# A change to a kernel

A Trainium2 kernel in Tile for eight cores. Each change is traced through the code before it is run; then its result is given, and at the end why.

## The inputs

From the reference program:

~~~python
kernel_name = 'mk_metaformer_d1_conv_nchw384_r2_16ce35'
~~~

The reference program's inputs, by name, type and shape, before any split over the cores:

~~~text
x: bfloat16 [16, 192, 32, 32]
L0_conv_temperature: bfloat16 [8, 1, 1]
L0_conv_qkv_w: bfloat16 [576, 192]
L0_conv_qkv_b: bfloat16 [576]
L0_conv_proj_w: bfloat16 [192, 192]
L0_conv_proj_b: bfloat16 [192]
L0_ffn_gate_w: bfloat16 [192, 4]
L0_ffn_gate_b: bfloat16 [4]
L0_ffn_w1: bfloat16 [4, 192, 768]
L0_ffn_b1: bfloat16 [4, 768]
L0_ffn_w2: bfloat16 [4, 768, 192]
L0_ffn_b2: bfloat16 [4, 192]
~~~

## The kernel

This version passes the check below. Parts that the changes do not touch are left out, as marked.

~~~python
import math
from concourse import bass, mybir
from concourse.masks import make_identity
BF = mybir.dt.bfloat16
F32 = mybir.dt.float32
I32 = mybir.dt.int32
ACT = mybir.ActivationFunctionType
OP = mybir.AluOpType
AX = mybir.AxisListType
ET = mybir.EngineType
def input_shard_spec():
    return {"x": (("core_a", "core_b", "hbm"), None, None, None)}
def kernel(tc, ins, outs):
    nc = tc.nc
    out = outs[0]
    x = ins["x"]
    p = "L0_conv_"
    f = "L0_ffn_"
    PE, DVE, SC, POOL, SP = nc.tensor, nc.vector, nc.scalar, nc.gpsimd, nc.sync
    with (
        tc.sbuf_pool(name="const", bufs=1) as cp,
        tc.sbuf_pool(name="work", bufs=2) as wk,
        tc.sbuf_pool(name="small", bufs=4) as sm,
        tc.sbuf_pool(name="probs", bufs=6) as pp,
        tc.psum_pool(name="ps_s", bufs=3) as ps_s,
        tc.psum_pool(name="ps_o", bufs=1) as ps_o,
        tc.psum_pool(name="ps_m", bufs=1) as ps_m,
        tc.manual_schedule(engines={ET.PE, ET.Activation, ET.DVE, ET.Pool}),
    ):
        SC.preload_act_table(ACT.Abs_reciprocal_sqrt)
        xs = [cp.tile([96, 2, 1024], BF, name=f"x{b}") for b in range(2)]
        xv = [x[b].rearrange("(t p) h w -> p t (h w)", p=96) for b in range(2)]
        wq = cp.tile([96, 6, 192], BF, name="wq")
# ... lines 34 to 38 left out
        braw = cp.tile([128, 2], BF, name="braw")
        DVE.memset(braw[:], 0.0)
        traw = cp.tile([128, 1], BF, name="traw")
# ... lines 42 to 48 left out
        temp1 = cp.tile([128, 8], BF, name="temp1")
# ... lines 50 to 53 left out
        qkvb = cp.tile([128, 384], BF, name="qkvb")
        SP.dma_start(out=qkvb[:], in_=ins[p + "qkv_b"][0:384].unsqueeze(0).broadcast_to([128, 384]))
        SP.dma_start(out=xs[1][:], in_=xv[1])
        wp = cp.tile([96, 2, 192], BF, name="wp")
        SP.dma_start(out=wp[:], in_=ins[p + "proj_w"].rearrange("(t p) c -> p t c", p=96))
        ident = cp.tile([128, 128], BF, name="ident")
        wTp = cp.tile([96, 2, 2, 4, 32], BF, name="wTp")
        blk = cp.tile([128, 128], BF, name="blk")
        ones = cp.tile([96, 96], BF, name="ones")
        eps6 = cp.tile([96, 1], F32, name="eps6")
# ... lines 64 to 66 left out
        DVE.memset(wTp[:], 0.0)
        POOL.memset(blk[:], 0.0)
        for h in range(4):
            POOL.memset(blk[32 * h : 32 * h + 24, 32 * h : 32 * h + 32], 1.0)
        id24 = ident[:].rearrange("p (h d) -> p h d", d=32)[:, :, 24:25]
        POOL.tensor_copy(blk[:].rearrange("p (h d) -> p h d", d=32)[:, :, 24:25], id24)
        state = {"due": 0, "set": [], "more": 0, "bank": "m", "sent": -1}
        def mis(shape, dt, name):
            if state["bank"] == "s":
                return ps_s.tile(shape, dt, name=name, tag="s")
            return ps_m.tile(shape, dt, name=name, tag="m")
        def rsqrt(dst, src, shape, tag):
            y0 = sm.tile(shape, F32, name="y0", tag=tag + "y0", bufs=1)
            a = sm.tile(shape, F32, name="ra", tag=tag + "ra", bufs=1)
            y1 = sm.tile(shape, F32, name="y1", tag=tag + "y1", bufs=1)
            def guess():
                DVE.tensor_scalar(y0[:].bitcast(I32), src.bitcast(I32), -0.5, float(0x5F3759DF), OP.mult, OP.add)
            def it(cur, nxt):
                DVE.scalar_tensor_tensor(a[:], cur, -0.5, cur, OP.mult, OP.mult)
                DVE.tensor_tensor(a[:], a[:], src, OP.mult)
                DVE.scalar_tensor_tensor(nxt, a[:], 1.5, cur, OP.add, OP.mult)
            return [lambda: (guess(), it(y0[:], y1[:])), lambda: it(y1[:], dst)]
        warm = cp.tile([128, 512], BF, name="warm")
        DVE.memset(warm[:], 0.0)
        wps = ps_o.tile([128, 512], F32, name="wps", tag="o")
        for i in range(8):
            PE.matmul(wps[:], warm[:, 0:128], warm[:], start=i == 0, stop=i == 7)
        def busy(n):
            for _ in range(n):
                PE.matmul(wps[:], warm[:, 0:128], warm[:], start=True, stop=True)
        wsum = sm.tile([96, 6], F32, name="wsum", bufs=1)
        wmean = sm.tile([96, 6], F32, name="wmean", bufs=1)
        wc = cp.tile([96, 6, 192], BF, name="wc")
        wT = cp.tile([96, 2, 576], BF, name="wT")
        def centre(ts, t0, n):
            DVE.tensor_reduce(wsum[:, t0 : t0 + n], wq[:, t0 : t0 + n, :], AX.X, OP.add)
            DVE.tensor_scalar(wmean[:, t0 : t0 + n], wsum[:, t0 : t0 + n], 1.0 / 192, None, OP.mult)
            for t in ts:
                DVE.tensor_scalar(wc[:, t, :], wq[:, t, :], wmean[:, t : t + 1], None, OP.subtract)
        centre((0, 2), 0, 4)
        psA = ps_m.tile([96, 2, 2, 96], BF, name="psA", tag="m")
# ... lines 108 to 110 left out
        xsq = cp.tile([96, 2, 1024], BF, name="xsq0", tag="hT1")
        xn = cp.tile([96, 2, 1024], BF, name="xn", tag="hT0")
# ... lines 113 to 119 left out
        for hf in range(2):
            sl = slice(hf * 512, hf * 512 + 512)
            s = ps_s.tile([96, 2, 512], F32, name="lnps", tag="s")
# ... lines 123 to 127 left out
        m2 = [wk.tile([96, 512], F32, name="m2", tag="uqb") for _ in range(2)]
        var = [wk.tile([96, 512], F32, name="var", tag="urn") for _ in range(2)]
        rstd0 = [wk.tile([96, 512], BF, name="rstd0", tag="osb") for _ in range(2)]
        m24 = cp.tile([128, 1], F32, name="m24")
        DVE.tensor_reduce(m24[:], id24, AX.XY, OP.add)
        tv = cp.tile([128, 1], F32, name="tv")
        DVE.tensor_copy(tv[:], traw[:])
        bv2 = cp.tile([128, 2], F32, name="bv2")
        DVE.tensor_copy(bv2[:], braw[:])
        na = cp.tile([128, 1], F32, name="na")
        DVE.scalar_tensor_tensor(na[:], tv[:], -1.0, tv[:], OP.mult, OP.min)
        tm = cp.tile([128, 1], F32, name="tm")
        DVE.tensor_scalar(tm[:], tv[:], -1.0, 1.0, OP.mult, OP.add)
        bqo = cp.tile([128, 1], F32, name="bqo")
        bsq = cp.tile([128, 2], F32, name="bsq")
        tq = cp.tile([128, 1], F32, name="tq")
# ... lines 144 to 146 left out
        tempf = cp.tile([128, 8], F32, name="tempf")
        DVE.tensor_copy(tempf[:], temp1[:])
        tabs = cp.tile([128, 8], F32, name="tabs")
        DVE.scalar_tensor_tensor(tabs[:], tempf[:], -1.0, tempf[:], OP.mult, OP.max)
        tneg = cp.tile([128, 8], F32, name="tneg")
        DVE.tensor_scalar(tneg[:], tabs[:], -1.0, None, OP.mult)
        tflag = cp.tile([1, 2], F32, name="tflag")
        DVE.tensor_reduce(tflag[:, 0:1], tabs[0:1, :], AX.X, OP.max)
        tflagi = cp.tile([1, 1], I32, name="tflagi")
# ... lines 156 to 163 left out
        m24n = cp.tile([128, 1], F32, name="m24n")
# ... lines 165 to 179 left out
        qkT = [cp.tile([128, 4, 1024], BF, name=f"qkT{b}") for b in range(2)]
        def unit_a(w, hf):
            sl = slice(hf * 512, hf * 512 + 512)
            s = ps_s.tile([128, 2, 512], F32, name="un", tag="s")
# ... lines 184 to 191 left out
            sq = wk.tile([128, 512], BF, name="usq", tag="usq")
            SC.activation(sq[:], s[:, 0, :], ACT.Square, bias=bsq[:, w : w + 1])
            qb = wk.tile([128, 512], F32, name="uqb", tag="uqb")
# ... lines 195 to 199 left out
        def unit_b(w, hf, u):
            s, sq, qb = u
            sl = slice(hf * 512, hf * 512 + 512)
            PE.matmul(s[:, 1, :], blk[:], sq[:], start=True, stop=True)
            rn = wk.tile([128, 512], F32, name="urn", tag="urn")
            SC.activation(rn[:], s[:, 1, :], ACT.Abs_reciprocal_sqrt)
            DVE.scalar_tensor_tensor(qkT[0][:, 2 * w, sl], rn[:], 1e12, qb[:], OP.min, OP.mult)
        def wt_prep(ts, dst):
            ps = ps_m.tile([96, 2, 2, 96], BF, name="wps", tag="m")
            for cc in range(2):
                for i, t in enumerate(ts):
                    PE.transpose(ps[:, cc, i, :], wc[:, t, cc * 96 : (cc + 1) * 96], ident[0:96, 0:96])
            for cc in range(2):
                DVE.tensor_copy(dst(cc), ps[:, cc, :, :])
# ... lines 214 to 229 left out
        va = [cp.tile([128, 8, 8, 32], BF, name=f"va{b}") for b in range(2)]
        for b in range(2):
            POOL.memset(va[b][:, :, :, 24:32], 0.0)
            POOL.memset(va[b][:, :, :, 24:25], 1.0)
        qkn = cp.tile([128, 8, 4, 4, 32], BF, name="qkn")
        POOL.memset(qkn[:, :, :, :, 24:32], 0.0)
        POOL.memset(qkn[:, :, 2:4, :, 24:25], 1.0)
        sel4 = cp.tile([128, 4], BF, name="sel4")
        POOL.tensor_copy(sel4[:].unsqueeze(2), id24)
        gwa = cp.tile([128, 4], BF, name="gwa")
        gwb = cp.tile([128, 4], BF, name="gwb")
        gwr = cp.tile([128, 4], BF, name="gwr")
        POOL.memset(gwb[:], 0.0)
        SP.dma_start(out=gwa[:], in_=ins[f + "gate_w"][0:128, :])
        SP.dma_start(out=gwb[0:63, :], in_=ins[f + "gate_w"][128:191, :])
        SP.dma_start(out=gwr[:], in_=ins[f + "gate_w"][191:192, :].broadcast_to([128, 4]))
        w1x = cp.tile([128, 3, 4, 3, 128], BF, name="w1x")
        wrow = cp.tile([128, 4, 768], BF, name="wrow", tag="every0")
# ... lines 248 to 250 left out
        for e in range(4):
            for u in range(2):
                for i in range(3):
                    r = (64, 0)[i] if u == 1 and i < 2 else 64 * i
                    n = 63 if i == 2 else 64
                    SP.dma_start(
                        out=w1x[64 * u : 64 * u + n, i, e, :, :],
# ... lines 258 to 261 left out
        pb = cp.tile([128, 192], BF, name="pb")
        POOL.memset(pb[:], 0.0)
        SP.dma_start(out=pb[24:25, :], in_=ins[p + "proj_b"][:].unsqueeze(0))
        bv = cp.tile([128, 2, 128], BF, name="bv")
        POOL.memset(bv[:], 0.0)
        for g in range(2):
            for h in range(4):
                o = 384 + g * 96 + h * 24
                SP.dma_start(
                    out=bv[32 * h : 32 * h + 24, g, 24:25], in_=ins[p + "qkv_b"][o : o + 24].unsqueeze(1)
                )
        w2 = cp.tile([128, 4, 6, 192], BF, name="w2")
        for e in range(4):
            SP.dma_start(out=w2[:, e, :, :], in_=ins[f + "w2"][e].rearrange("(k p) c -> p k c", p=128))
        b2b = cp.tile([16, 4, 192], BF, name="b2b")
        POOL.memset(b2b[:], 0.0)
        for t in range(4):
            SP.dma_start(out=b2b[4 * t : 4 * t + 4, t, :], in_=ins[f + "b2"][:, :])
        aT = [cp.tile([128, 2, 512], BF, name=f"aT{k}") for k in range(2)]
        yt = cp.tile([128, 4, 384], BF, name="yt")
        POOL.memset(yt[:, :, 319:320], 1.0)
        POOL.memset(yt[:, :, 383:384], 1.0)
        yT = [cp.tile([128, 3, 512], BF, name="yT0")]
        x1 = [cp.tile([128, 4, 192], F32, name=f"x1_{k}", tag=f"x1_{k % 3}") for k in range(4)]
        hT = {}
        gat = [cp.tile([128, 4, 4], F32, name=f"gat{k}") for k in range(4)]
        pw = cp.tile([128, 2, 192], BF, name="pw")
        gws = {}
        def prep_wt(ts, g):
            def go():
                for t in ts:
                    if t % 2:
                        DVE.tensor_scalar(wc[:, t, :], wq[:, t, :], wmean[:, t : t + 1], None, OP.subtract)
                ps = mis([96, 2, 2, 96], BF, "wps")
                for cc in range(2):
                    for i, t in enumerate(ts):
                        PE.transpose(ps[:, cc, i, :], wc[:, t, cc * 96 : (cc + 1) * 96], ident[0:96, 0:96])
                for cc in range(2):
                    dst = wT[:, cc, 0:384].rearrange("p (w g o) -> p w g o", w=2, g=2)[:, :, g, :]
                    DVE.tensor_copy(dst, ps[:, cc, :, :])
            return go
        def prep_offsets():
            for t in range(8):
                POOL.tensor_copy(qkn[:, t, 0:2, :, 24], tneg[:].rearrange("p (g h) -> p g h", g=2))
        def prep_proj():
            wpp = cp.tile([96, 2, 8, 32], BF, name="wpp")
            POOL.memset(wpp[:], 0.0)
            DVE.tensor_copy(wpp[:, :, :, 0:24], wp[:].rearrange("p t (h d) -> p t h d", d=24))
            ps = mis([128, 2, 192], BF, "wps")
# ... lines 311 to 316 left out
                    )
            DVE.tensor_copy(pw[:], ps[:])
        def prep_bias():
            ps = mis([128, 192], F32, "wps")
            for g in range(2):
                PE.matmul(ps[:], bv[:, g, :], pw[:, g, :], start=g == 0, stop=g == 1)
            t = sm.tile([128, 192], F32, name="pbt", bufs=1)
            DVE.tensor_tensor(t[:], ps[:], pb[:], OP.add)
            DVE.tensor_tensor(pw[:, 0, :], pw[:, 0, :], t[:], OP.add)
        def prep_w1(e, u, i, eng):
            wr = wrow[:, e, :].rearrange("p (j u q) -> p u j q", u=2, q=128)
            sl = slice(64 * u, 64 * u + (63 if i == 2 else 64))
            eng.tensor_tensor(w1x[sl, i, e, :, :], w1x[sl, i, e, :, :], wr[sl, u, :, :], OP.subtract)
        def prep_gates():
            ga = sm.tile([128, 4], F32, name="ga", bufs=1)
            DVE.tensor_tensor(ga[:], gwa[:], gwr[:], OP.subtract)
            hi = cp.tile([128, 4], BF, name="gahi")
            DVE.tensor_copy(hi[:], ga[:])
            lo = cp.tile([128, 4], BF, name="galo")
            DVE.tensor_tensor(lo[:], ga[:], hi[:], OP.subtract)
            gb = sm.tile([64, 4], F32, name="gb", bufs=1)
            DVE.tensor_tensor(gb[:], gwb[0:64, :], gwr[0:64, :], OP.subtract)
            bb = cp.tile([128, 4], BF, name="gbb")
            DVE.memset(bb[:], 0.0)
            DVE.tensor_copy(bb[0:64, :], gb[:])
            gl = cp.tile([64, 4], BF, name="gblo")
# ... lines 343 to 345 left out
            zr = cp.tile([1, 4], BF, name="gbz")
# ... lines 347 to 349 left out
        class Qk:
            def __init__(self, b):
                self.b = b
                self.qk = cp.tile([128, 8, 4, 96], BF, name=f"qk{b}", tag="qk")
                self.n2 = cp.tile([128, 4, 8, 4], F32, name=f"n2{b}", tag="n2")
                self.rn = cp.tile([128, 4, 8, 4], F32, name=f"rn{b}", tag="rn")
                self.rstd = cp.tile([128, 8], F32, name=f"rstd{b}", tag="rstd")
                self.red = []
            def square(self):
                self.x2 = cp.tile([96, 2, 1024], BF, name=f"xsq{self.b}", tag="hT1")
                for h in range(2):
                    sl = slice(h * 512, (h + 1) * 512)
                    POOL.tensor_tensor(self.x2[:, :, sl], xs[1][:, :, sl], xs[1][:, :, sl], OP.mult)
            def stats(self):
                ps = mis([128, 8, 4], F32, "stps")
                for t in range(8):
                    sl = slice(t * 128, (t + 1) * 128)
                    for cc in range(2):
                        PE.matmul(ps[:, t, 0:2], xs[1][:, cc, sl], ones[:, 0:2], start=cc == 0, stop=cc == 1)
                    for cc in range(2):
                        PE.matmul(ps[:, t, 2:4], self.x2[:, cc, sl], ones[:, 0:2], start=cc == 0, stop=cc == 1)
                self.st = sm.tile([128, 8, 4], F32, name="stsb", bufs=1)
                DVE.tensor_copy(self.st[:], ps[:])
            def stats_items(self):
                v2 = sm.tile([128, 8], F32, name="v2")
                def go():
                    mu = sm.tile([128, 8], F32, name="mu", bufs=1)
                    DVE.tensor_scalar(mu[:], self.st[:, :, 0], 1.0 / 192, None, OP.mult)
                    mu2 = sm.tile([128, 8], F32, name="mu2", bufs=1)
                    DVE.tensor_tensor(mu2[:], mu[:], mu[:], OP.mult)
                    vr = sm.tile([128, 8], F32, name="vr", bufs=1)
                    DVE.scalar_tensor_tensor(vr[:], self.st[:, :, 2], 1.0 / 192, mu2[:], OP.mult, OP.subtract)
                    DVE.tensor_scalar(v2[:], vr[:], 0.0, 1e-6, OP.max, OP.add)
                return [go] + rsqrt(self.rstd[:], v2[:], [128, 8], "st")
            def part(self, ts, runs, gs):
# ... lines 385 to 401 left out
                for j, t in enumerate(ts):
# ... lines 403 to 409 left out
                    sqt = wk.tile([128, n, 96], BF, name="sqt", tag="sqt", bufs=4)
                    DVE.tensor_tensor(sqt[:], dst, dst, OP.mult)
                    self.red.append((t, gs, sqt))
            def reduce(self, left=0):
                while len(self.red) > left:
                    t, gs, sqt = self.red.pop(0)
                    DVE.tensor_reduce(
                        self.n2[:, gs, t, :], sqt[:].rearrange("p g (h d) -> p g h d", d=24), AX.X, OP.add
                    )
            def norm_items(self, gs):
                n = len(range(4)[gs])
                nn = sm.tile([128, n, 8, 4], F32, name="nn", tag=f"nn{n}", bufs=1)
                rs = self.rs = sm.tile([128, n, 8, 4], F32, name="rs", tag=f"rs{n}", bufs=1)
                def floor():
                    self.reduce()
                    DVE.tensor_scalar(nn[:], self.n2[:, gs, :, :], 1e-24, None, OP.max)
                def fin():
                    for i, g in enumerate(range(4)[gs]):
                        if g < 2:
                            tb = tempf[:, 4 * g : 4 * g + 4].unsqueeze(1).broadcast_to([128, 8, 4])
                            DVE.tensor_tensor(rs[:, i, :, :], rs[:, i, :, :], tb, OP.mult)
                return [floor] + rsqrt(rs[:], nn[:], [128, n, 8, 4], f"nr{n}") + [fin]
            def scale(self, t, gs, eng):
                for i, g in enumerate(range(4)[gs]):
                    eng.tensor_tensor(
                        qkn[:, t, g, :, 0:24],
                        self.qk[:, t, g, :].rearrange("p (h d) -> p h d", d=24),
                        self.rs[:, i, t, :].unsqueeze(2).broadcast_to([128, 4, 24]),
                        OP.mult,
                    )
            def trans(self, j, gs):
                n = len(range(4)[gs])
                ps = mis([128, n, 512], BF, "tps")
                for i, g in enumerate(range(4)[gs]):
                    for t in range(4):
                        PE.transpose(
                            ps[:, i, t * 128 : (t + 1) * 128],
                            qkn[:, j * 4 + t, g, :, :].rearrange("p h d -> p (h d)"),
                            ident[:],
                        )
                DVE.tensor_copy(qkT[self.b][:, gs, j * 512 : (j + 1) * 512], ps[:])
            def v(self, ts):
# ... lines 452 to 462 left out
                for j, t in enumerate(ts):
                    i = ps[:, j, :].rearrange("p (h d) -> p h d", d=24)
                    DVE.tensor_scalar(va[1][:, t, :, 0:24], i, self.rstd[:, t : t + 1], None, OP.mult)
            def job(self, runs, gs, trs, per):
                n = len(range(4)[gs])
                its = []
                for t in range(0, 8, per):
                    def go(ts=tuple(range(t, t + per))):
                        self.part(ts, runs, gs)
                        self.reduce(2)
                    its.append((96 * n * per, -9, go, 1.35))
                for fn, us in zip(self.norm_items(gs), (1.1, 0.9, 0.7, 0.2)):
                    its.append((0, -2, fn, us))
                for j in range(2):
                    for t in (j * 4 + 1, j * 4, j * 4 + 3, j * 4 + 2):
                        us = 0.2 if t % 2 else 0.17 * n
                        its.append((0, -2, lambda t=t: self.scale(t, gs, POOL if t % 2 else DVE), us))
                    tr = []
                    for i, tr_ in enumerate(trs):
                        gap = 0.3 * n if i == 0 else -2
                        tr.append((512 * len(range(4)[tr_]), gap, lambda j=j, tr_=tr_: self.trans(j, tr_), 0.6))
                    if j == 1:
                        tr.append((0, -9, lambda: setattr(self, "done", True), 0.0))
                    its.append((0, -9, lambda tr=tr: (end.update(tr=end["part"]), qs["tr"].extend(tr)), 0.0))
                return its
        mx = cp.tile([128, 8, 8], F32, name="mx")
        mxb = cp.tile([128, 8, 8], BF, name="mxb")
        def fallback(b, gs, nts):
            with tc.If(flag != 0):
                for g in gs:
                    for hh in range(4):
                        h = 4 * g + hh
                        r = slice(32 * hh, 32 * hh + 24)
                        for nt in nts:
                            ps = ps_s.tile([128, 2, 512], F32, name="mps", tag="s")
                            for m in range(2):
                                PE.matmul(
                                    ps[:, m, :],
                                    qkT[b][r, g, nt * 128 : (nt + 1) * 128],
                                    qkT[b][r, 2 + g, m * 512 : (m + 1) * 512],
                                    start=True,
                                    stop=True,
                                )
                            DVE.tensor_reduce(mx[:, h, nt : nt + 1], ps[:], AX.XY, OP.max)
                            DVE.tensor_scalar(mxb[:, h, nt : nt + 1], mx[:, h, nt : nt + 1], -1.0, None, OP.mult)
                for g in gs:
                    for nt in nts:
                        sl = slice(nt * 128, (nt + 1) * 128)
                        em = wk.tile([128, 4, 32], BF, name="emx", tag="usq")
                        DVE.memset(em[:], 0.0)
                        DVE.tensor_copy(em[:, :, 24], mxb[:, 4 * g : 4 * g + 4, nt])
                        ps = ps_s.tile([128, 128], F32, name="eps", tag="s")
                        PE.matmul(ps[:], em[:].rearrange("p h d -> p (h d)"), ident[:], start=True, stop=True)
                        DVE.scalar_tensor_tensor(
                            qkT[b][:, g, sl], qkT[b][:, g, sl], m24n[:, 0:1], ps[:], OP.mult, OP.add
                        )
        back, pend, now_seq = [], [], [0]
        qs = {key: [] for key in ("v0", "prep", "tr", "proj", "norm", "gate", "stat", "part", "v", "ffn2")}
        end = {key: 0.0 for key in qs}
        fs = {"T": 0.0, "D": 0.0, "cols": 0, "tol": 0.2}
        KEEP = (800, 800)
        def dve(us):
            us *= 1.0 if now_seq[0] < 3 else 0.9
            fs["D"] = max(fs["D"], fs["T"]) + us
            return fs["D"]
        def head(key):
            lst = qs[key]
            return lst[0] if lst and end[key] + lst[0][1] <= fs["T"] + fs["tol"] else None
        def run(key):
            c, gap, fn, us = qs[key].pop(0)
            if us:
                end[key] = dve(us)
            fn()
        def free_items(ahead=1.0):
            for key in qs:
                while head(key) and head(key)[0] == 0 and (fs["D"] - fs["T"] < ahead or head(key)[3] == 0):
                    run(key)
        def pick(keys=None):
            for key in keys or qs:
                it = head(key)
                if it and it[0] and (key != "ffn2" or fs["D"] - fs["T"] < 2.2):
                    fs["cols"] += it[0]
                    run(key)
                    return True
            return False
        def slot(two=False, base=0.9, least=1.9, keys=None):
            fs["cols"] = 0
            if back:
                back.pop(0)()
            pick(keys)
            if two:
                state["bank"] = "s"
                pick()
                state["bank"] = "m"
            free_items(1.6 if now_seq[0] < 3 else 3.2)
            fs["T"] += max(least, base + fs["cols"] / 1700)
        def keep(dst):
            while fs["cols"] < KEEP[now_seq[0] < 4]:
                n = min(512, KEEP[now_seq[0] < 4] - fs["cols"])
                PE.matmul(dst[:, 0:n], warm[:, 0:128], warm[:, 0:n], start=True, stop=True, skip_group_check=True)
                fs["cols"] += n
        def burn(n):
            ps = ps_s.tile([128, 512], F32, name="dps", tag="s")
            for _ in range(n):
                PE.matmul(ps[:], warm[:, 0:128], warm[:], start=True, stop=True, skip_group_check=True)
        banks_all = ["m", "s", "s", "s"]
        def wide(n=1, keys=None):
            for _ in range(n):
                banks_all.append(banks_all.pop(0))
                state["bank"] = banks_all[-1]
                fs["cols"] = 0
                if now_seq[0] > 3:
                    fs["tol"] = 0.1
                    free_items(2.0)
                if not pick(keys):
                    fs["T"] += 0.3
                state["bank"] = "m"
                if now_seq[0] < 4:
                    free_items(2.0)
                else:
                    fs["tol"] = 0.7
                fs["T"] += fs["cols"] / 1700
        def left(keys):
            return [it for key in keys for it in qs[key] if it[0]]
        def finish(keys):
            while any(qs[key] for key in keys):
                wide(1, keys)
        def pv(st, mt, pts):
            blk, b, g, o, done = st
            if mt == 0:
                o = st[3] = ps_o.tile([128, 512], F32, name="o", tag="o")
            n = blk[2] * 128
            w = 4 // blk[2]
            for u in range(w):
                for h in range(4):
                    PE.matmul(
                        o[32 * h : 32 * h + 32, 0:n],
                        va[b][:, mt + u, g * 4 + h, :],
                        pts[h // 2][:, h % 2, u * n : u * n + n],
                        start=mt + u == 0,
                        stop=mt + u == 7,
                        skip_group_check=True,
                    )
            if mt + w == 8:
                osb = wk.tile([128, 512], BF, name="osb", tag="osb")
                DVE.tensor_copy(osb[:, 0:n], o[:, 0:n])
                done(osb)
        def flush(n=1):
            while pend and n:
                pv(*pend.pop(0))
                n -= 1
        def quad(b, blk, g, mt, st):
            s_, t0, nt = blk
            q0 = (s_ % 2) * 512 + t0 * 128
            n = nt * 128
            tiles = [ps_s.tile([128, 2, 512], F32, name="s", tag="s") for _ in range(2)]
            keep(tiles[0][:, 0, :])
            for u in range(4 // nt):
                for j in range(2):
                    for hp in (1, 0):
                        r = slice(32 * (2 * hp + j), 32 * (2 * hp + j) + 25)
                        PE.matmul(
                            tiles[hp][:, j, u * n : u * n + n],
                            qkT[b][r, 2 + g, (mt + u) * 128 : (mt + u + 1) * 128],
                            qkT[b][r, g, q0 : q0 + n],
                            start=True,
                            stop=True,
                            skip_group_check=True,
                        )
            pts = []
            for hp in range(2):
                pt = pp.tile([128, 2, 512], BF, name="pt", tag="pt")
                SC.activation(pt[:], tiles[hp][:], ACT.Exp)
                pts.append(pt)
            two = now_seq[0] >= 4 and (len(left(("norm", "proj", "gate"))) > 1 or len(left(("ffn2",))) > 5)
            if now_seq[0] >= 8:
                two = two or len(left(("norm", "proj", "gate", "ffn2"))) > 8 - 4 * (now_seq[0] - 8) - mt // 2
            if state["due"]:
                two = len(left(state["set"])) + state["more"] > state["due"]
                state["due"] -= 1
            if len(pend) >= 2:
                flush()
            pend.append((st, mt, pts))
            slot(two)
            if mt == 0 and len(pend) == 2 and now_seq[0] >= 3:
                flush()
        def norm_items(blk, g, osb):
# ... lines 650 to 652 left out
            def den():
                ps = mis([128, 4 * nt], F32, "dnps")
                for nt_ in range(nt):
                    PE.matmul(
                        ps[:, nt_ * 4 : nt_ * 4 + 4],
                        osb[:, nt_ * 128 : (nt_ + 1) * 128],
                        sel4[:],
                        start=True,
                        stop=True,
                    )
                r = sm.tile([128, 16], F32, name="rden", bufs=2)
                DVE.reciprocal(r[:, 0 : 4 * nt], ps[:])
                rb = cell["r"] = wk.tile([128, 16, 32], BF, name="rdenb", tag="rdenb")
# ... lines 666 to 668 left out
            def mul():
                ps = mis([128, n], F32, "bcps")
                for t in range(nt):
                    PE.matmul(
                        ps[:, t * 128 : (t + 1) * 128],
                        cell["r"][:, t * 4 : t * 4 + 4, :].rearrange("p h d -> p (h d)"),
                        ident[:],
                        start=True,
                        stop=True,
                    )
                DVE.tensor_tensor(aT[s_ % 2][:, g, c0 : c0 + n], osb[:, 0:n], ps[:], OP.mult)
            return [(100, 0.1, den, 0.55), (128 * nt, 0.1, mul, 0.15 * nt)]
        def proj_items(blk):
            s_, t0, nt = blk
            b, nh = s_ // 2, s_ % 2
            id_ = f"{s_}{t0}"
            mv = cp.tile([128, nt, 2], F32, name=f"mv{id_}", tag=f"mv{nt}")
            rs = cp.tile([128, nt], F32, name=f"rsn{id_}", tag=f"rsn{nt}")
            a, y, xr = aT[s_ % 2], yt, x1[s_]
            def proj(t):
# ... lines 689 to 707 left out
                for j in range(2):
                    st = sm.tile([128, 6], F32, name="st")
                    DVE.bn_stats(st[:], xr[:, t0 + t + j, :])
                    DVE.bn_aggr(mv[:, t + j, :], st[:])
            ve = sm.tile([128, nt], F32, name="ve", tag=f"ve{nt}")
            def var_eps():
                DVE.tensor_scalar(ve[:], mv[:, :, 1], 1e-5, None, OP.add)
            def norm(t):
                eng = DVE
                for c0, d0, n in ((0, 0, 128), (128, 256, 63)):
                    eng.tensor_scalar(
                        y[:, t0 + t, d0 : d0 + n],
                        xr[:, t0 + t, c0 : c0 + n],
                        mv[:, t, 0:1],
                        rs[:, t : t + 1],
                        OP.subtract,
                        OP.mult,
                    )
            def dup(t):
                t2 = slice(t0 + t, t0 + t + 2)
                eng = DVE if blk == (3, 2, 2) else POOL
                eng.tensor_copy(y[:, t2, 128:192], y[:, t2, 64:128])
                eng.tensor_copy(y[:, t2, 192:256], y[:, t2, 0:64])
                eng.tensor_copy(y[:, t2, 320:383], y[:, t2, 256:319])
            def tr(c0, n):
                ps = mis([128, n, nt * 128], BF, "trps")
                for cc in range(n):
                    for t in range(nt):
                        PE.transpose(
                            ps[:, cc, t * 128 : (t + 1) * 128],
                            y[:, t0 + t, (c0 + cc) * 128 : (c0 + cc + 1) * 128],
                            ident[:],
                        )
                DVE.tensor_copy(yT[s_ % 2][:, c0 : c0 + n, t0 * 128 : (t0 + nt) * 128], ps[:])
# ... lines 742 to 753 left out
        def gate_items(blk):
# ... lines 755 to 758 left out
            def tmp(shape, name):
                return sm.tile(shape, F32, name=name, tag=f"{name}{nt}", bufs=2)
            def gates():
                ps = mis(b3, F32, "gps")
                for t in range(nt):
                    sl = slice((t0 + t) * 128, (t0 + t + 1) * 128)
                    PE.matmul(ps[:, t, :], yT[s_ % 2][:, 0, sl], gws["a"][:], start=True, stop=False)
                    PE.matmul(ps[:, t, :], yT[s_ % 2][:, 0, sl], gws["al"][:], start=False, stop=False)
                    PE.matmul(ps[:, t, :], yT[s_ % 2][:, 2, sl], gws["b"][:], start=False, stop=True)
                gs = cell["s"] = tmp(b3, "gs")
                DVE.tensor_copy(gs[:], ps[:])
            def g1():
                gs = cell["s"]
                m1 = tmp([128, nt], "m1")
                DVE.tensor_reduce(m1[:], gs[:], AX.X, OP.max)
                sc = cell["c"] = tmp(b3, "sc")
                DVE.tensor_tensor(sc[:], gs[:], m1[:].unsqueeze(2).broadcast_to(b3), OP.subtract)
            def tanh():
                th = cell["th"] = tmp(b3, "th")
                SC.activation(th[:], cell["c"][:], ACT.Tanh, scale=0.5)
            def ex():
                th = cell["th"]
                a = tmp(b3, "exa")
                DVE.tensor_scalar(a[:], th[:], -1.0, 1.0, OP.mult, OP.add)
                r = tmp(b3, "exr")
                DVE.reciprocal(r[:], a[:])
                e = cell["e"] = tmp(b3, "ex")
                DVE.scalar_tensor_tensor(e[:], th[:], 1.0, r[:], OP.add, OP.mult)
            def g1b():
                sc = cell["c"]
                s2 = tmp(b3, "s2")
                DVE.tensor_scalar(s2[:], sc[:], 0.0, -3.0e38, OP.is_ge, OP.mult)
                s3 = tmp(b3, "s3")
                DVE.tensor_tensor(s3[:], s2[:], sc[:], OP.add)
                m2_ = tmp([128, nt], "m2_")
                DVE.tensor_reduce(m2_[:], s3[:], AX.X, OP.max)
                mk = tmp(b3, "mk")
                DVE.tensor_tensor(mk[:], sc[:], m2_[:].unsqueeze(2).broadcast_to(b3), OP.is_ge)
                cell["k"] = mk
            def g2():
                ex, mk = cell["e"], cell["k"]
                em = tmp(b3, "em")
                DVE.tensor_tensor(em[:], mk[:], ex[:], OP.mult)
                se = tmp([128, nt], "se")
                DVE.tensor_reduce(se[:], ex[:], AX.X, OP.add)
                cell["m"], cell["d"] = em, se
            def g2b():
                em, se = cell["m"], cell["d"]
                sme = tmp([128, nt], "sme")
                DVE.tensor_reduce(sme[:], em[:], AX.X, OP.add)
                dn = tmp([128, nt], "dn")
                DVE.scalar_tensor_tensor(dn[:], se[:], 1e-9, sme[:], OP.mult, OP.add)
                rd = tmp([128, nt], "rd")
                DVE.reciprocal(rd[:], dn[:])
                DVE.tensor_tensor(
                    gk[:, t0 : t0 + nt, :], em[:], rd[:].unsqueeze(2).broadcast_to(b3), OP.mult
                )
            def g3():
                gb = sm.tile([128, 4 * nt], BF, name="gb", tag=f"gb{nt}", bufs=2)
                DVE.tensor_copy(gb[:], gk[:, t0 : t0 + nt, :].rearrange("p t e -> p (t e)"))
                ps = mis([4 * nt, 128], BF, "gtps")
                PE.transpose(ps[:], gb[:], ident[:])
                gT = gTs[blk] = cp.tile([16, 128], BF, name=f"gT{s_}{t0}", tag=f"gT{len(gTs) % 2}")
                DVE.tensor_copy(gT[0 : 4 * nt, :], ps[:])
            its = [(150, 0.1, gates, 0.2), (0, -2, g1, 0.4), (0, -2, g1b, 0.9), (0, -0.5, tanh, 0.01)]
            its += [(0, 1.0, ex, 0.6), (0, -2, g2, 0.3), (0, -2, g2b, 0.9), (100, 0.1, g3, 0.3)]
            return its + [(0, -9, lambda: half_done(blk), 0.0)]
        halves = {}
        def half_done(blk):
            halves[blk] = halves.get(blk, 0) + 1
            if halves[blk] == 2:
                qs["ffn2"].extend(ffn2_items(blk))
        def ffn1_chunk(blk, c):
            s_, t0, nt = blk
            n, c0 = nt * 128, t0 * 128
            if c == 0 and t0 == 0:
                while s_ > 1 and s_ - 2 not in sent_all:
                    wide()
                hT[s_] = cp.tile([128, 24, 512], BF, name=f"hT_{s_}", tag=f"hT{s_ % 2}")
            s = ps_s.tile([128, 2, 512], F32, name="s", tag="s")
# ... lines 839 to 855 left out
        sent_all = []
        gTs = {}
        def ffn2(blk, t, es, defer=False):
            s_ = blk[0]
            if s_ not in ots:
                ots[s_] = cp.tile([128, 4, 192], BF, name=f"ot{s_}", tag="ot", bufs=2)
            ps = mis([128, len(es), 192], F32, "f2ps")
            sl = slice(t * 128, (t + 1) * 128)
            for i, e in enumerate(es):
                for q in range(6):
                    PE.matmul(
# ... lines 867 to 870 left out
                        stop=q == 5,
                        skip_group_check=True,
                    )
            def evac():
                for i, e in enumerate(es):
                    dst = ots[s_][:, t, :] if e == 3 else x1[s_][:, t, :]
                    DVE.scalar_tensor_tensor(
                        dst, ps[:, i, :], gat[s_][:, t, e : e + 1], x1[s_][:, t, :], OP.mult, OP.add
                    )
            if defer:
                return evac
            tmp = wk.tile([128, len(es), 192], F32, name="f2t", tag="uqb")
            gk = gat[s_][:, t, es[0] : es[-1] + 1].unsqueeze(2).broadcast_to([128, len(es), 192])
            DVE.tensor_tensor(tmp[:], ps[:], gk, OP.mult)
            for i, e in enumerate(es):
                dst = ots[s_][:, t, :] if e == 3 else x1[s_][:, t, :]
                POOL.tensor_tensor(dst, tmp[:, i, :], x1[s_][:, t, :], OP.add)
        def fin(blk, t0, n):
            s_, b0, nt = blk
            ps = mis([96, 2, n * 128], F32, "trps")
            for t in range(n):
                for cc in range(2):
                    c = slice(cc * 96, (cc + 1) * 96)
                    dst = ps[:, cc, t * 128 : (t + 1) * 128]
                    PE.matmul(dst, ots[s_][:, t0 + t, c], ident[:], start=True, stop=False, skip_group_check=True)
                    PE.matmul(
                        dst,
                        b2b[0 : 4 * nt, t0 + t - b0, c],
                        gTs[blk][0 : 4 * nt, :],
                        start=False,
                        stop=True,
                        skip_group_check=True,
                    )
            send(s_, ps, t0 * 128, n * 128)
        def ffn2_items(blk):
            s_, t0, nt = blk
            items = []
            for t in range(t0, t0 + nt):
                items += [(1150, -9, lambda t=t, e=e: ffn2(blk, t, (e, e + 1)), 0.6) for e in (0, 2)]
                if t % 2:
                    items.append((600, 1.3, lambda t=t: fin(blk, t - 1, 2), 0.5))
            items.append((0, -9, lambda: sent_all.append(s_), 0.0))
            return items
        ov = out.rearrange("(r b) (c p) h w -> b p r c (h w)", b=2, p=96)
        def send(k, ps, c0, n):
            b, nh = k // 2, k % 2
            i = state["sent"] = state["sent"] + 1
            mine = cp.tile([96, 2, n], BF, name=f"mine{i}", tag=f"mine{i % 2}")
            every = cp.tile([96, 8, 2, n], BF, name=f"every{i}", tag=f"every{i % 2}")
            DVE.tensor_copy(mine[:], ps[:])
            with tc.collective(replica_groups=[list(range(8))], shared_outs=[every[:]], sems=1) as cc:
                (recv,) = cc.sems
                cc.remote_dma_broadcast_einops(every[:], mine[:], remote_sem=recv, repeat="R p c f -> S p R c f")
                cc.wait_inc(recv, 16, acquire=[every[:]])
            for c in range(2):
                SP.dma_start(out=ov[b, :, :, c, nh * 512 + c0 : nh * 512 + c0 + n], in_=every[:, :, c, :])
        q0, q1 = Qk(0), Qk(1)
        yT.append(cp.tile([128, 3, 512], BF, name="yT1", tag="qk"))
        odd = slice(1, 4, 2)
        def spawn(key, lst):
            return (0, -9, lambda: qs[key].extend(lst), 0.0)
        def v_items(q):
            return [(450, -9, lambda t=t: q.v((t, t + 1)), 0.6) for t in range(0, 8, 2)]
        qs["v0"] += [(c, min(i, 1) * 0.5, fn, us) for i, (c, gap, fn, us) in enumerate(v_items(q0))]
        qs["part"] += [(300, -9, prep_wt((1, 3), 1), 0.8), (0, -9, prep_offsets, 0.0)]
        qs["part"] += q0.job([(1, 1), (3, 1)], odd, [odd], 2)
        q0.done = False
        parts1 = q1.job([(0, 4)], slice(0, 4), [slice(2, 4), slice(0, 2)], 1)
        def start_b1():
            end["stat"] = end["prep"] = fs["T"]
            qs["stat"] += [(0, -9, q1.square, 0.01), (300, -9, prep_wt((0, 2), 0), 0.5), (700, 4.5, q1.stats, 0.1)]
            qs["stat"] += [(0, -2, fn, us) for fn, us in zip(q1.stats_items(), (0.9, 0.9, 0.7))]
            qs["stat"] += [spawn("part", parts1), spawn("v", v_items(q1))]
            qs["prep"] += [(400, 11, prep_proj, 0.8), (400, 0.1, prep_bias, 0.5), (0, -9, prep_gates, 1.0)]
            for e in range(4):
                for u in range(2):
                    for i in range(3):
                        eng = POOL
                        back.append(lambda e=e, u=u, i=i, eng=eng: prep_w1(e, u, i, eng))
        ready, ready_ = [], []
        def admit():
            if ready and ready[0] == (3, 0, 2):
                ready_.append(ready.pop(0))
                qs["gate"].extend(gate_items((3, 0, 2)))
        def after(blk, g):
            def done(osb):
                end["norm"] = max(end["norm"], dve(0.6))
                qs["norm"].extend(norm_items(blk, g, osb))
                if g == 1:
                    qs["norm"].append((0, -9, lambda: start_proj(blk), 0.0))
            def start_proj(blk):
                end["proj"] = max(end["proj"], end["norm"])
                qs["proj"].extend(proj_items(blk))
                qs["proj"].append((0, 0.1, lambda: ready.append(blk), 0.0))
            return done
        light = [key for key in qs if key != "ffn2"]
        def ffn_block(blk):
            qs["gate"].extend(gate_items(blk))
            for c in range(12):
                ffn1_chunk(blk, c)
                if c:
                    flush()
                    slot(base=1.0, least=1.1, keys=light)
            half_done(blk)
        blocks = [(0, 0, 4), (1, 0, 4), (2, 0, 4), (3, 0, 2), (3, 2, 2)]
        seq = [(0, 0), (1, 0), (0, 1), (1, 1), (2, 0), (2, 1), (3, 0), (3, 1), (4, 0), (4, 1)]
        set0 = ("v0", "part", "tr")
        set1 = ("stat", "part", "tr", "v")
        for i, (k, g) in enumerate(seq):
            now_seq[0] = i
            blk = blocks[k]
            s_, t0, nt = blk
            b = s_ // 2
            if i == 0:
                fallback(0, (0,), range(8))
                state.update(due=16, set=set0, more=30)
            elif i == 2:
                while not q0.done:
                    wide(1, ("tr",))
                burn(2)
                fallback(0, (1,), range(8))
                state.update(due=16, set=set1 + ("prep", "norm", "proj"), more=30)
            elif i == 4:
                finish(set1)
                burn(2)
                fallback(1, (0, 1), range(8))
            elif i == 3:
                fs["tol"] = 0.7
            st = [blk, b, g, None, after(blk, g)]
            for mt in range(0, 8, 4 // nt):
                quad(b, blk, g, mt, st)
                if (i, mt) == (0, 5):
                    start_b1()
                if ready and ready[0][0] < 3 and not back and i >= 4 and len(left(("gate", "ffn2"))) < (2 if i < 8 else 9):
                    ffn_block(ready.pop(0))
                admit()
        def go(key, bank="m"):
            while qs[key] and not qs[key][0][0]:
                run(key)
            state["bank"] = bank
            if qs[key]:
                run(key)
            state["bank"] = "m"
            while qs[key] and not qs[key][0][0]:
                run(key)
        def f2(blk, t, es, bank):
            state["bank"] = bank
            r = ffn2(blk, t, es, True)
            state["bank"] = "m"
            return r
        A, B = blocks[3:]
        while A not in ready_:
            if ready and ready[0][0] < 3:
                ffn_block(ready.pop(0))
            admit()
            wide()
        finish(("norm", "proj", "gate"))
        banks = ["m", "s"]
        chunks = [lambda c=c: ffn1_chunk(A, c) for c in range(6)]
        fill = [lambda: go("ffn2", banks[0]) for _ in left(("ffn2",))]
        second = [lambda t=t, e=e: ffn2(A, t, (e, e + 1)) for e in (0, 2) for t in (0, 1)]
        second.append(lambda: fin(A, 0, 2))
        def filler():
            banks.append(banks.pop(0))
            if fill:
                fill.pop(0)()
            elif chunks:
                chunks.pop(0)()
            elif second:
                state["bank"] = banks[0]
                second.pop(0)()
                state["bank"] = "m"
        flush(9)
        filler()
        go("norm")
        filler()
        go("norm")
        filler()
        go("proj")
        while chunks:
            chunks.pop(0)()
        go("proj")
        filler()
        qs["gate"].extend(gate_items(B))
        go("gate")
        for c in range(6):
            ffn1_chunk(B, c)
            filler()
            if c == 4:
                while fill or second:
                    filler()
        f2(B, 2, (0, 1), "m")()
        f2(B, 3, (0, 1), "s")()
        f2(B, 2, (2, 3), "m")()
        go("gate", "s")
        f2(B, 3, (2, 3), "m")()
        fin(B, 2, 2)
~~~

## The check

Each version is built for the chip and then run in the instruction-level simulator with its race detector on. The run must end, and the outputs must be finite and agree with the reference within bounds. A version can fail by a data race, a semaphore race, a deadlock, NaN or inf, wrong values, a read of memory that it has not written, or a refusal by the build. The simulator fills memory that was never written with NaN and refuses most reads of bytes that still belong to an earlier tile. Tile gives a tile its slot at its first write; tiles of one tag take their slots in the order in which the code first writes them, while other ready work may be reordered; a deadlock over slots is found when the kernel is built.

## Change 1, to the kernel above

~~~diff
--- before.py
+++ after.py
@@ -70,7 +70,7 @@
             POOL.memset(blk[32 * h : 32 * h + 24, 32 * h : 32 * h + 32], 1.0)
         id24 = ident[:].rearrange("p (h d) -> p h d", d=32)[:, :, 24:25]
         POOL.tensor_copy(blk[:].rearrange("p (h d) -> p h d", d=32)[:, :, 24:25], id24)
-        state = {"due": 0, "set": [], "more": 0, "bank": "m", "sent": -1}
+        state = {"due": 0, "set": [], "more": 0, "bank": "m", "sent": -1, "hold": False, "tail": False}
         def mis(shape, dt, name):
             if state["bank"] == "s":
                 return ps_s.tile(shape, dt, name=name, tag="s")
@@ -273,10 +273,13 @@
         w2 = cp.tile([128, 4, 6, 192], BF, name="w2")
         for e in range(4):
             SP.dma_start(out=w2[:, e, :, :], in_=ins[f + "w2"][e].rearrange("(k p) c -> p k c", p=128))
-        b2b = cp.tile([16, 4, 192], BF, name="b2b")
+        b2b = cp.tile([128, 4, 192], BF, name="b2b")
         POOL.memset(b2b[:], 0.0)
         for t in range(4):
             SP.dma_start(out=b2b[4 * t : 4 * t + 4, t, :], in_=ins[f + "b2"][:, :])
+        gTb = [cp.tile([128, 128], BF, name=f"gTb{k}") for k in range(3)]
+        for k in range(3):
+            POOL.memset(gTb[k][:], 0.0)
         aT = [cp.tile([128, 2, 512], BF, name=f"aT{k}") for k in range(2)]
         yt = cp.tile([128, 4, 384], BF, name="yt")
         POOL.memset(yt[:, :, 319:320], 1.0)
@@ -320,7 +323,7 @@
             ps = mis([128, 192], F32, "wps")
             for g in range(2):
                 PE.matmul(ps[:], bv[:, g, :], pw[:, g, :], start=g == 0, stop=g == 1)
-            t = sm.tile([128, 192], F32, name="pbt", bufs=1)
+            t = wk.tile([128, 192], F32, name="pbt", tag="uqb")
             DVE.tensor_tensor(t[:], ps[:], pb[:], OP.add)
             DVE.tensor_tensor(pw[:, 0, :], pw[:, 0, :], t[:], OP.add)
         def prep_w1(e, u, i, eng):
@@ -516,8 +519,10 @@
                         DVE.scalar_tensor_tensor(
                             qkT[b][:, g, sl], qkT[b][:, g, sl], m24n[:, 0:1], ps[:], OP.mult, OP.add
                         )
+        set1 = ("stat", "part", "tr", "v")
         back, pend, now_seq = [], [], [0]
         qs = {key: [] for key in ("v0", "prep", "tr", "proj", "norm", "gate", "stat", "part", "v", "ffn2")}
+        light = [key for key in qs if key != "ffn2"]
         end = {key: 0.0 for key in qs}
         fs = {"T": 0.0, "D": 0.0, "cols": 0, "tol": 0.2}
         KEEP = (800, 800)
@@ -533,14 +538,14 @@
             if us:
                 end[key] = dve(us)
             fn()
-        def free_items(ahead=1.0):
-            for key in qs:
+        def free_items(ahead=1.0, keys=None):
+            for key in keys or qs:
                 while head(key) and head(key)[0] == 0 and (fs["D"] - fs["T"] < ahead or head(key)[3] == 0):
                     run(key)
         def pick(keys=None):
             for key in keys or qs:
                 it = head(key)
-                if it and it[0] and (key != "ffn2" or fs["D"] - fs["T"] < 2.2):
+                if it and it[0] and (key != "ffn2" or fs["D"] - fs["T"] < 3.0):
                     fs["cols"] += it[0]
                     run(key)
                     return True
@@ -552,9 +557,9 @@
             pick(keys)
             if two:
                 state["bank"] = "s"
-                pick()
+                pick(light)
                 state["bank"] = "m"
-            free_items(1.6 if now_seq[0] < 3 else 3.2)
+            free_items(1.6 if now_seq[0] < 3 else 2.2, set1 if state["hold"] else None)
             fs["T"] += max(least, base + fs["cols"] / 1700)
         def keep(dst):
             while fs["cols"] < KEEP[now_seq[0] < 4]:
@@ -578,7 +583,7 @@
                     fs["T"] += 0.3
                 state["bank"] = "m"
                 if now_seq[0] < 4:
-                    free_items(2.0)
+                    free_items(2.0, keys)
                 else:
                     fs["tol"] = 0.7
                 fs["T"] += fs["cols"] / 1700
@@ -634,9 +639,7 @@
                 pt = pp.tile([128, 2, 512], BF, name="pt", tag="pt")
                 SC.activation(pt[:], tiles[hp][:], ACT.Exp)
                 pts.append(pt)
-            two = now_seq[0] >= 4 and (len(left(("norm", "proj", "gate"))) > 1 or len(left(("ffn2",))) > 5)
-            if now_seq[0] >= 8:
-                two = two or len(left(("norm", "proj", "gate", "ffn2"))) > 8 - 4 * (now_seq[0] - 8) - mt // 2
+            two = now_seq[0] >= 4 and (len(left(("norm", "proj", "gate"))) > 1)
             if state["due"]:
                 two = len(left(state["set"])) + state["more"] > state["due"]
                 state["due"] -= 1
@@ -818,7 +821,7 @@
                 DVE.tensor_copy(gb[:], gk[:, t0 : t0 + nt, :].rearrange("p t e -> p (t e)"))
                 ps = mis([4 * nt, 128], BF, "gtps")
                 PE.transpose(ps[:], gb[:], ident[:])
-                gT = gTs[blk] = cp.tile([16, 128], BF, name=f"gT{s_}{t0}", tag=f"gT{len(gTs) % 2}")
+                gT = gTs[blk] = gTb[len(gTs) % 3]
                 DVE.tensor_copy(gT[0 : 4 * nt, :], ps[:])
             its = [(150, 0.1, gates, 0.2), (0, -2, g1, 0.4), (0, -2, g1b, 0.9), (0, -0.5, tanh, 0.01)]
             its += [(0, 1.0, ex, 0.6), (0, -2, g2, 0.3), (0, -2, g2b, 0.9), (100, 0.1, g3, 0.3)]
@@ -879,6 +882,8 @@
                     )
             if defer:
                 return evac
+            if state["tail"]:
+                return evac()
             tmp = wk.tile([128, len(es), 192], F32, name="f2t", tag="uqb")
             gk = gat[s_][:, t, es[0] : es[-1] + 1].unsqueeze(2).broadcast_to([128, len(es), 192])
             DVE.tensor_tensor(tmp[:], ps[:], gk, OP.mult)
@@ -895,8 +900,8 @@
                     PE.matmul(dst, ots[s_][:, t0 + t, c], ident[:], start=True, stop=False, skip_group_check=True)
                     PE.matmul(
                         dst,
-                        b2b[0 : 4 * nt, t0 + t - b0, c],
-                        gTs[blk][0 : 4 * nt, :],
+                        b2b[:, t0 + t - b0, c],
+                        gTs[blk][:],
                         start=False,
                         stop=True,
                         skip_group_check=True,
@@ -963,7 +968,6 @@
                 qs["proj"].extend(proj_items(blk))
                 qs["proj"].append((0, 0.1, lambda: ready.append(blk), 0.0))
             return done
-        light = [key for key in qs if key != "ffn2"]
         def ffn_block(blk):
             qs["gate"].extend(gate_items(blk))
             for c in range(12):
@@ -975,7 +979,6 @@
         blocks = [(0, 0, 4), (1, 0, 4), (2, 0, 4), (3, 0, 2), (3, 2, 2)]
         seq = [(0, 0), (1, 0), (0, 1), (1, 1), (2, 0), (2, 1), (3, 0), (3, 1), (4, 0), (4, 1)]
         set0 = ("v0", "part", "tr")
-        set1 = ("stat", "part", "tr", "v")
         for i, (k, g) in enumerate(seq):
             now_seq[0] = i
             blk = blocks[k]
@@ -998,6 +1001,7 @@
                 fs["tol"] = 0.7
             st = [blk, b, g, None, after(blk, g)]
             for mt in range(0, 8, 4 // nt):
+                state["hold"] = i == 3 and mt >= 6
                 quad(b, blk, g, mt, st)
                 if (i, mt) == (0, 5):
                     start_b1()
@@ -1040,6 +1044,7 @@
                 state["bank"] = banks[0]
                 second.pop(0)()
                 state["bank"] = "m"
+        state["tail"] = True
         flush(9)
         filler()
         go("norm")
~~~

### Trace

1. Hunks in order.
 - `state` gains `hold` and `tail`.
 - `b2b` grows from 16 to 128 partitions. Three persistent `gTb` tiles [128,128] bf16 are added and zeroed on Pool.
 - `pbt` moves from the `sm` pool to `wk` tag `uqb`.
 - `set1` and `light` are defined earlier.
 - `free_items` takes keys. The ffn2 gate in `pick` goes from 2.2 to 3.0. The second pick in `slot` becomes `pick(light)`. The limit 3.2 becomes 2.2, restricted to `set1` while `hold` is set.
 - `wide` passes `keys` to `free_items` when `now_seq[0] < 4`.
 - `two` loses its ffn2 terms and its `now_seq >= 8` term.
 - `gT` becomes one of `gTb`, replacing tags gT0/gT1.
 - `ffn2` returns `evac()` when `tail` is set.
 - `fin` uses all 128 rows of `b2b` and `gTs[blk]`.
 - `hold` and `tail` are set in the main loop and before `flush(9)`.

2. Space. `b2b` keeps 4*192*2 = 1536 bytes per partition, because a 16-partition tile already reserved those bytes on every partition. `gTb` adds 3*256 = 768 bytes, the two gT tags give back 512, and `pbt` gives back 768 in `sm`. The net is 512 bytes less. `pbt` needs 768 bytes of a `uqb` slot that holds [128,512] F32, 2048 bytes, so it fits.

3. Could `pbt` wait on a `uqb` slot for ever? Earlier holders are `m2` and the `qb` tiles, whose shown last reader is `unit_b`; the calls of the units are in omitted lines before the queues. Later holders are the `f2t` tiles. `pbt` is last read by `DVE.tensor_tensor(pw[:, 0, :], pw[:, 0, :], t[:], OP.add)` in the same function. No holder depends on an instruction issued after the next holder's write, so no cycle.

4. Are the new rows in `fin` written and harmless? `POOL.memset(b2b[:], 0.0)` and `POOL.memset(gTb[k][:], 0.0)` cover all 128 rows, and the DMAs then place b2 in rows 4t..4t+3 of column block t. The matmul is lhsT [128,96], rhs [128,128], out [96,128], bf16 operands in SBUF, legal. Assignments by `len(gTs) % 3`: blocks 0,1,2 take gTb[0..2], A takes gTb[0], B takes gTb[1]. A writes only 8 rows, so rows 8..15 keep block 0's gates. A uses `t0 + t - b0` = 0 or 1, where `b2b` is nonzero only in rows 0..7. Stale finite gates multiply zero, so the sum is right.

5. The old tag would have held a tile until release; the fixed buffers only follow code order. Can A's `g3` be issued before block 0's last `fin`? A's gates are queued in `admit`, which needs A at the front of `ready`, so `ffn_block` of block 2 has run. Its chunk 0 loops `while s_ > 1 and s_ - 2 not in sent_all: wide()`, and the sent entry for 0 follows its fins in the FIFO. B's gates are queued after `while chunks: chunks.pop(0)()`, and A's chunk 0 waits for 1 in `sent_all`. Both reuses come after the old reads; the dependency tracking supplies the waits.

6. The most dangerous hunk is `free_items(2.0, keys)` in `wide`. At i == 2 the loop is `while not q0.done: wide(1, ("tr",))`. The `done` entry reaches "tr" only through zero-column entries of "part", which this call no longer serves. If q0's part entries remain then, the build spins for ever. The model clock must be run.
 - Both picks are on for 16 slots: `more` = 30 exceeds `due` ≤ 16.
 - Slot 0, T=0: v0 (D=0.6), then `prep_wt` (D=1.4); `prep_offsets` is free. T=1.9.
 - Slots 1, 2, 3: one v0 and one part each. D=3.85, 5.8, 7.75; T=3.8, 5.7, 7.6.
 - Slot 4: the fourth part, D=9.1; `floor` has 7.1 <= 7.8 and D-T=1.5 < 1.6, so D=10.2. T=9.5.
 - Slot 5: the first rsqrt entry, D=11.1; the second sits at the limit 1.6 and may slip. T=11.4. `start_b1` follows.
 - Slot 6: `square`, then second rsqrt, `fin`, and scales of t=1,0,3 by D=13.05. T=13.3.
 - Slot 7: `prep_wt` (D=13.8), scale t=2, then the first extension of "tr", then scales 5,4,7,6; the last starts near 1.58 < 1.6, or slips one slot. The final extension has us = 0 and runs.

7. So q0's part entries drain by slot 7 or 8, with about eight slots left before i == 2. The transposes have gap 0.6 after end about 15.2: slot 9 (T=17.1) and slot 10 take them, and `done` follows by `free_items`. The loop is not entered, or has only "tr" left, which the restricted call serves. The other `wide` calls come with `now_seq[0]` >= 4, where the unrestricted `free_items(2.0)` still runs first, so `finish(set1)` ends.

8. Does `hold` strand anything? It is true only for i == 3, mt 6 and 7. `finish(set1)` at i == 4 uses `wide`, which ignores it, and the next `quad` clears it. Zero-column proj entries wait two slots only.

9. Slower ffn2: could a buffer be overwritten early? `x1[3]` shares tag x1_0 with `x1[0]`, and A's proj is issued at i = 8. `yT[1]` is rewritten by A's `tr`, so `ffn_block` of block 1 must precede that. `back` has 24 entries, popped one per slot from slot 6, so it is empty by i = 3, mt 5. Block 0's attention ends early in i = 3, so its ffn_block falls about i = 4. Its ffn2 has 10 column items. The slots of i = 4..7 are 32, each with a first pick open to ffn2, against roughly 15 to 20 norm and proj items that also take the second pick. Block 0's ffn2 ends around i = 6 and block 1's ffn_block follows before i = 8, where the bound also rises to 9. `proj_items` is partly left out, so this count is an estimate, with wide slack.

10. `osb` has two slots. The one from i = 8 needs the `mul` of i = 6 issued; norm stands before ffn2 in `qs`, and its items have columns, so `hold` does not touch them. The one from i = 9 is written in `flush(9)`, after `finish(("norm", "proj", "gate"))`. No cycle.

11. Tail. `evac()` computes ps * gate + x1 on VectorE with one PSUM input, the rule the Trainium skill's PSUM page sets (at most one PSUM tensor). For e == 3 it writes `ots`, as the other path does; `f2` already uses it. Extra leftover items enlarge `fill`; `go` tolerates an empty queue, and `second` starts after `fill` and `chunks` are empty, so `ots[3]` follows `fin` of block 1. `while fill or second: filler()` drains the rest before B's last steps.

12. `set1` and `light` are assigned before any call that reads them, and `light` follows `qs`. No name is unbound.

13. Weighing. No certain fault appears. The riskiest new access is the read of all of `gTs[blk][:]` with stale rows, closed by `POOL.memset(b2b[:], 0.0)` and the chunk-0 wait on `sent_all`. The restricted `wide` closes by the hand-run clock. The residual risk is a schedule order in the slower ffn2 draining. The forecast is a pass.

Verdict before the run: it passes the check (chance of passing: 85 in 100).

### Result

The version passed the check.

## Why change 1 passed

A near version deadlocked:

~~~text
concourse.bass_interp.DeadlockException: Deadlock detected!
Tile gT30_3918 (needed by I-3919, InstTensorCopy from kernel.py::821) is waiting for a slot of tag 'gT1' of pool 'const' (bufs=1); all of that tag's slots are held by gT10_3041.
Tile dnps_3945 (needed by I-3946, InstMatmult from kernel.py::655) is waiting for a slot of tag 'm' of pool 'ps_m' (bufs=1); all of that tag's slots are held by gtps_3916.
If the tiles on a line above must be live at the same time, raise bufs= for their tag or give some of them another tag.
Core 0, ins I-3947, InstMatmult from kernel.py::655 deadlocked waiting for instruction I-3946, InstMatmult from kernel.py::655 to start in instruction I-3947
[cut]
~~~

From that version to this one (the hunks that bear on the fault; 11 others are left out):

~~~diff
--- before.py
+++ after.py
@@ -274,8 +274,11 @@
         for e in range(4):
             SP.dma_start(out=w2[:, e, :, :], in_=ins[f + "w2"][e].rearrange("(k p) c -> p k c", p=128))
-        b2b = cp.tile([16, 4, 192], BF, name="b2b")
+        b2b = cp.tile([128, 4, 192], BF, name="b2b")
         POOL.memset(b2b[:], 0.0)
         for t in range(4):
             SP.dma_start(out=b2b[4 * t : 4 * t + 4, t, :], in_=ins[f + "b2"][:, :])
+        gTb = [cp.tile([128, 128], BF, name=f"gTb{k}") for k in range(3)]
+        for k in range(3):
+            POOL.memset(gTb[k][:], 0.0)
         aT = [cp.tile([128, 2, 512], BF, name=f"aT{k}") for k in range(2)]
         yt = cp.tile([128, 4, 384], BF, name="yt")
@@ -818,5 +822,5 @@
                 ps = mis([4 * nt, 128], BF, "gtps")
                 PE.transpose(ps[:], gb[:], ident[:])
-                gT = gTs[blk] = cp.tile([16, 128], BF, name=f"gT{s_}{t0}", tag=f"gT{len(gTs) % 2}")
+                gT = gTs[blk] = gTb[len(gTs) % 3]
                 DVE.tensor_copy(gT[0 : 4 * nt, :], ps[:])
             its = [(150, 0.1, gates, 0.2), (0, -2, g1, 0.4), (0, -2, g1b, 0.9), (0, -0.5, tanh, 0.01)]
@@ -895,6 +901,6 @@
                     PE.matmul(
                         dst,
-                        b2b[0 : 4 * nt, t0 + t - b0, c],
-                        gTs[blk][0 : 4 * nt, :],
+                        b2b[:, t0 + t - b0, c],
+                        gTs[blk][:],
                         start=False,
                         stop=True,
~~~

The tightest place is where block A = `(3, 0, 2)` stores its gates. In the near version `tag=f"gT{len(gTs) % 2}"` gave blocks 0 to 2 the tags gT0, gT1, gT0 and block A gT1, which gT10 of block 1 still held.

The message shows the cycle. gT30's copy waits for gT10. `dnps` waits for the only "m" slot, held by `gtps`, which that copy must read. Only block 1's `fin` matmuls read gT10, so at least one of them has yet to run; the message shows the PE stopped at the `dnps` matmul, so that `fin` stands behind it in the PE stream.

This version uses `gTb[len(gTs) % 3]`: block A takes buffer 0 and B takes buffer 1. Block A therefore depends on block 0's `fin` calls alone. They come earlier in the code, because block 2's first chunk loops on `while s_ > 1 and s_ - 2 not in sent_all`, and `admit` needs block 2 to have left `ready`. Block A's own first chunk does the same for block 1 before B's gates are queued.

The full-height read in `fin` is sound: `gTb` and `b2b` are zeroed, and leftover gate rows meet zero rows of `b2b`. The deciding rule is that a tile keeps its tag's slot until all its accesses are done; the message shows it at work, with gT10 still holding gT1. The near version was refused at build, so nothing reached a chip.

The trace in hindsight. Step 5 decided it: block A's reuse follows block 0's last `fin`, and B's follows block 1's. It did not say that two tags would make block A wait on block 1.

Step 9 is false in "The slots of i = 4..7 are 32". `seq` 6 and 7 use `nt` = 2, four quads each, so these groups have 8+8+4+4 = 24, apart from the 11 slots inside each `ffn_block`. Its "wide slack" was a guess, and its proj count rested on left-out lines; in the near run block 1's `gT` was still held when block A's copy came.

The hand-run clock of steps 6 and 7 recounts correctly. The pass settles step 9's doubt about `x1` and `yT` reuse for this build.

To carry over. When a change slows one queue of deferred work, list for each rotating tag which earlier block's reader must be emitted before the next writer, using the rotation count, and find the loop in the code that forces that order.
